# Typed graph attention with time features, residual and layer norms

A Trainium2 kernel in raw Bass, and a series of changes to it. Each change is traced through the code, then its result is given.

The kernel projects node rows to keys, values and queries, sorts the edges by owner through indirect stores, then scores, normalises and aggregates them for two edge directions before an output projection with two normalisations. In `scores` each turn n = 2 * i + h uses the buffer set `h`: gpsimd gathers rows, the tensor engine expands queries and time features, the scalar engine takes sines, the vector engine forms the scores and the sync queue spills rows. Inside a block, ordering between engines is by hand-written semaphores, mostly one per kind of event, whose counts in the loops name the turn. Many consecutive vector instructions that depend on each other go through `link`, which raises a chain semaphore and waits for it before the next instruction is issued.

## The inputs

The reference program's inputs, by name, type and shape:

~~~text
x: float32 [6250, 256]
src: int32 [200000]
dst: int32 [200000]
edge_attr_5: float32 [200000, 5]
node_type_19: int32 [6250]
L0_gnn_Wk: float32 [19, 256, 192]
L0_gnn_bk: float32 [19, 192]
L0_gnn_Wq: float32 [19, 256, 192]
L0_gnn_bq: float32 [19, 192]
L0_gnn_Wv: float32 [19, 256, 192]
L0_gnn_bv: float32 [19, 192]
L0_gnn_Wa: float32 [19, 512, 256]
L0_gnn_ba: float32 [19, 256]
L0_gnn_gamma: float32 [19, 256]
L0_gnn_beta: float32 [19, 256]
L0_gnn_w_time: float32 [32]
L0_gnn_b_time: float32 [32]
~~~

## The kernel

This version passes the check below. Parts that the changes do not touch are left out, as marked.

~~~python
import math
from contextlib import ExitStack
import numpy as np
import concourse.bass as bass
from concourse import mybir
F32 = mybir.dt.float32
BF16 = mybir.dt.bfloat16
I32 = mybir.dt.int32
ALU = mybir.AluOpType
ACT = mybir.ActivationFunctionType
AX = mybir.AxisListType.X
P = 128
MAGIC = 12582912.0
LOW = -1.0e38
PAD_LO = 128.0
LN_EPS = 1e-05
class Sizes:
    def __init__(self, x, dst, Wk, Wa, w_time):
        self.N, self.IN = x.shape
        self.E = dst.shape[0]
        self.T, _, self.PROJ = Wk.shape
        self.TD = w_time.shape[0]
# ... lines 23 to 42 left out
def chain(eng, sem, base=0):
    n = [0]
    def link(ins):
        n[0] += 1
        ins.then_inc(sem, 1)
        eng.wait_ge(sem, base + n[0])
    return link, n
def bc(ap, axis, count):
    shape = list(ap.shape)
    shape.insert(axis, count)
    return ap.unsqueeze(axis).broadcast_to(shape)
class Scope:
    held = []
    def __init__(self, nc, ctx, tag):
        self.nc, self.ctx, self.tag = nc, ctx, tag
    def sb(self, name, shape, dt=F32):
        return self.ctx.enter_context(self.nc.sbuf_tensor(f"{self.tag}_{name}", shape, dt))
    def pb(self, name, shape=(P, 512), dt=F32):
        return self.ctx.enter_context(self.nc.psum_tensor(f"{self.tag}_{name}", list(shape), dt))
    def sem(self, name):
        self.held.append(self.nc.alloc_semaphore(f"{self.tag}_{name}"))
# ... lines 64 to 76 left out
        def _(pool):
            link, _ = chain(pool, s_pool)
            link(nc.gpsimd.memset(k.ident[:], 0.0))
            link(nc.gpsimd.affine_select(out=k.ident[:], in_=k.ident[:], compare_op=ALU.not_equal, fill=1.0,
                                         base=0, pattern=[[-1, P]], channel_multiplier=1))
            link(nc.gpsimd.iota(k.ramp_i[:], pattern=[[1, P]], base=0, channel_multiplier=0))
        @block.vector
        def _(dve):
            link, _ = chain(dve, s_dve)
            dve.wait_ge(s_pool, 3)
            link(nc.vector.tensor_copy(k.ident_b[:], k.ident[:]))
            link(nc.vector.tensor_copy(k.ramp[:], k.ramp_i[:]))
            link(nc.vector.tensor_copy(k.ramp16[:], bc(k.ramp[:], 2, 16)))
def project(nc, k, S, x, ntype, Wk, bk, Wq, bq, Wv, bv, table):
    H, DK, PROJ, T, KC = S.H, S.DK, S.PROJ, S.T, S.KC
    TAIL = PROJ - (H - 1) * DK
    WN = 2 * PROJ + DK
    with ExitStack() as ctx:
        s = Scope(nc, ctx, "proj")
        W = s.sb("W", [P, KC, T, WN])
        Wqr = s.sb("Wqr", [P, KC, T, PROJ])
        B = s.sb("B", [T, WN])
# ... lines 99 to 115 left out
        def _(sp):
            for c in range(KC):
                r = slice(c * P, (c + 1) * P)
                sp.dma_start(W[:, c, :, 0:PROJ], Wv[:, r, :].rearrange("t p n -> p t n")).then_inc(s_w, 16)
                sp.dma_start(W[:, c, :, PROJ:2 * PROJ], Wk[:, r, :].rearrange("t p n -> p t n")).then_inc(s_w, 16)
                sp.dma_start(Wqr[:, c, :, :], Wq[:, r, :].rearrange("t p n -> p t n")).then_inc(s_w, 16)
            sp.dma_start(B[:, 0:PROJ], bv).then_inc(s_w, 16)
            sp.dma_start(B[:, PROJ:2 * PROJ], bk).then_inc(s_w, 16)
            sp.dma_start(Bqr[:], bq).then_inc(s_w, 16)
            def load(o, rows, n):
                sp.wait_ge(s_p, n)
                sp.dma_start(xr[0:rows, 0, :], x[bass.ds(o * P, rows), :]).then_inc(s_x, 16)
                sp.dma_start(ty[:, 0, 0:rows], bc(ntype[bass.ds(o * P, rows)], 0, P)).then_inc(s_x, 16)
                sp.wait_ge(s_pc, n + 1)
                sp.dma_start(table[bass.ds(o * P, rows), :], kv[0:rows, :]).then_inc(s_kv, 16)
            if full:
                with sp.Fori(0, full) as o:
                    load(o, P, o)
            load(full, S.LAST, full)
            sp.wait_ge(s_kv, 16 * S.NO)
        @block.gpsimd
        def _(pool):
            nc.gpsimd.iota(tid_i[:], pattern=[[0, 1]], base=0, channel_multiplier=1).then_inc(s_id, 1)
# ... lines 139 to 154 left out
            def tile(rows, n):
                dve.wait_ge(s_x, 32 * (n + 1))
                dve.wait_ge(s_p, n)
                nc.vector.tensor_scalar(oneT[:, 0:rows], ty[0:T, 0, 0:rows], tid[:, 0:1], None, ALU.is_equal)
                dve.wait_ge(s_xTc, n + 1)
                for t in range(T):
                    nc.vector.scalar_tensor_tensor(out=xm[:, t, :, 0:rows], in0=bc(ty[:, 0, 0:rows], 1, KC), scalar=float(t),
                                                   in1=xT[:, :, 0:rows], op0=ALU.is_equal, op1=ALU.mult).then_inc(s_m, 1)
# ... lines 163 to 167 left out
        def _(pe):
            pe.wait_ge(s_wq, 1)
            def tile(rows, n):
                pe.wait_ge(s_x, 32 * (n + 1))
                pe.wait_ge(s_xTc, n)
                for c in range(KC):
                    last = nc.tensor.transpose(pT[:, c * P:c * P + rows], xr[0:rows, 0, c * P:(c + 1) * P], k.ident[0:rows, 0:rows])
                last.then_inc(s_xT, 1)
                pe.wait_ge(s_pc, n)
                for t in range(T):
                    pe.wait_ge(s_m, n * T + t + 1)
                    for c in range(KC):
                        nc.tensor.matmul(pP[0:rows, 0:WN], xm[:, t, c, 0:rows], W[:, c, t, :], start=(t == 0 and c == 0), stop=False)
                nc.tensor.matmul(pP[0:rows, 0:WN], oneT[:, 0:rows], B[:], start=False, stop=True).then_inc(s_p, 1)
            if full:
                with pe.Fori(0, full) as o:
                    tile(P, o)
            tile(S.LAST, full)
        @block.scalar
        def _(act):
            def tile(o, rows, n):
                act.wait_ge(s_xT, n + 1)
                nc.scalar.activation(xT[:, :, 0:rows], pT[:, 0:KC * P].rearrange("p (c n) -> p c n", c=KC)[:, :, 0:rows], ACT.Copy).then_inc(s_xTc, 1)
                act.wait_ge(s_p, n + 1)
                act.wait_ge(s_kv, 16 * n)
                nc.scalar.activation(k.qs[0:rows, bass.ds(o * DK, DK)], pP[0:rows, 2 * PROJ:WN], ACT.Copy)
                nc.scalar.activation(kv[0:rows, :], pP[0:rows, 0:2 * PROJ], ACT.Copy).then_inc(s_pc, 1)
            act.wait_ge(s_wq, 1)
            if full:
                with act.Fori(0, full) as o:
                    tile(o, P, o)
            tile(full, S.LAST, full)
# ... lines 200 to 204 left out
def sort_edges(nc, k, S, src, dst, edge_attr, recs):
    CT, CE, REST, SG, NO, NT, REC = S.CT, S.CE, S.REST, S.SG, S.NO, S.NT, S.REC
    NG = CT // SG
# ... lines 208 to 222 left out
def count_owners(nc, k, S, src, dst, edge_attr, recs, raw, own, piece, ea, inval, ramp_hi, oh_lo, oh_hi, tri, sel, base):
    CT, CE, REST, SG, NO, NT, REC = S.CT, S.CE, S.REST, S.SG, S.NO, S.NT, S.REC
    NG = CT // SG
    TC = -(-NT // 4)
# ... lines 227 to 247 left out
        def _(sp):
            sp.wait_ge(s_c, 1)
            for d, a in enumerate((dst, src)):
                sp.dma_start(raw[:, d, 0:CE], a[0:CE * P].rearrange("(p c) -> p c", p=P)).then_inc(s_in, 16)
                if REST:
                    sp.dma_start(raw[0:REST, d, CE:CE + 1], a[CE * P:].unsqueeze(1)).then_inc(s_in, 16)
            sp.wait_ge(s_c, 2)
            sp.dma_start(ea[:, 0:CE, :], edge_attr[0:CE * P, :].rearrange("(p c) f -> p c f", p=P)).then_inc(s_ea, 16)
            if REST:
                sp.dma_start(ea[0:REST, CE, :], edge_attr[CE * P:, :]).then_inc(s_ea, 16)
            sp.wait_ge(s_c, 3)
            for d in range(2):
                r = recs[d].rearrange("(p c) f -> p c f", p=P)
                for n in range(8):
                    w = NT // 8
                    sp.dma_start(r[:, n * w:(n + 1) * w, :], padrec[:]).then_inc(s_pad, 16)
            sp.wait_ge(s_pad, 256)
            sp.wait_ge(s_ea, 32 if REST else 16)
        @block.gpsimd
        def _(pool):
            link, _ = chain(pool, s_prep)
            link(nc.gpsimd.iota(ramp_ti[:], pattern=[[1, NT]], base=0, channel_multiplier=0))
            link(nc.gpsimd.memset(ones[:], 1.0))
            link(nc.gpsimd.affine_select(out=triT[:], in_=ones[:], compare_op=ALU.is_gt, fill=0.0,
                                         base=0, pattern=[[1, P]], channel_multiplier=-1))
            link(nc.gpsimd.affine_select(out=tri[:], in_=ones[:], compare_op=ALU.is_gt, fill=0.0,
                                         base=0, pattern=[[-1, P]], channel_multiplier=1))
            link(nc.gpsimd.memset(sel[:], 0.0))
            v = sel[:].rearrange("r (d k) m -> r d k m", d=2)
            for off in (0, 16):
                for d in range(2):
                    link(nc.gpsimd.affine_select(out=v[:, d], in_=v[:, d], compare_op=ALU.not_equal, fill=1.0,
                                                 base=-off - 32 * d, pattern=[[-1, 16], [0, P]], channel_multiplier=1))
# ... lines 281 to 345 left out
def place_edges(nc, k, S, recs, raw, own, piece, ea, inval, ramp_hi, oh_lo, oh_hi, tri, sel, base):
    CT, SG, NO, NT, REC = S.CT, S.SG, S.NO, S.NT, S.REC
    NG, Q = CT // SG, S.SG // 4
    with ExitStack() as ctx:
# ... lines 350 to 409 left out
        def _(pe):
            for d in range(2):
                nc.tensor.matmul(pC[d][:, 0:NO], k.ident[:], base[:, d, :], start=True, stop=True).then_inc(s_cnt[d], 1)
            with pe.Fori(0, NG // 2) as i:
                for par in range(2):
# ... lines 415 to 420 left out
                    for q in range(Q):
# ... lines 422 to 434 left out
                        for t in range(4):
                            for d in range(2):
# ... lines 437 to 439 left out
                                nc.tensor.matmul(pC[d][:, 0:NO], oh_lo[:, par, d, :, 4 * q + t], oh_hi[:, par, d, :, 4 * q + t],
                                                 start=False, stop=True, skip_group_check=True).then_inc(s_cnt[d], 1)
                        last.then_inc(s_l, 1)
        @block.vector
        def _(dve):
            nc.vector.memset(piece_g[:], 0.0).then_inc(s_addr, 1)
            nc.vector.memset(slot[:], 0.0).then_inc(s_selr, 1)
            PER = 2 * 5
            with dve.Fori(0, NG // 2) as i:
                link, n_link = chain(dve, s_link, i * PER)
                for par in range(2):
                    g = 2 * i + par
                    dve.wait_ge(s_l, Q * g)
                    one_hots(nc, S, k, oh_lo, oh_hi, piece, ramp_hi, par, g * SG).then_inc(s_oh, 1)
                    dve.wait_ge(s_stage, 2 * g + 1)
                    for q in range(Q):
# ... lines 456 to 465 left out
                        nc.vector.tensor_tensor(prod[:, q % 2].rearrange("p (t d) o -> p t d o", d=2),
                                                pL[q % 2][:, 0:8 * NO].rearrange("p (t d o) -> p t d o", t=4, d=2),
                                                oh_hi[:, par, :, :, 4 * q:4 * q + 4].rearrange("p d o t -> p t d o"),
                                                ALU.mult).then_inc(s_selr, 1)
                        dve.wait_ge(s_selr, n + 2)
                        last = nc.vector.tensor_reduce(found[:, par, :, 4 * q:4 * q + 4].rearrange("p d t -> p t d"),
# ... lines 472 to 481 left out
        @block.gpsimd
        def _(pool):
            with pool.Fori(0, NG // 2) as i:
                for par in range(2):
                    pool.wait_ge(s_stage, 4 * i + 2 * par + 2)
                    pool.wait_ge(s_addr, 2 * i + par + 2)
                    pool.sem_inc(s_turn, 1)
                    for d in range(2):
                        for t in range(SG):
                            nc.gpsimd.indirect_dma_start(recs[d], bass.IndirectOffsetOnAxis(addr[:, par, d, t:t + 1], 0),
                                                         rec[:, par, d, t, :], None, bounds_check=P * NT - 1,
                                                         oob_is_err=False).then_inc(s_scat[par], 16)
            for par in range(2):
                pool.wait_ge(s_scat[par], (NG // 2) * 32 * SG)
def gather(nc, k, S, d, rec_d, table, spill, keys, att_d, w_time, b_time):
    NT, G, DK, PROJ, TD, H, REC, VW, ROW, NB = S.NT, S.G, S.DK, S.PROJ, S.TD, S.H, S.REC, S.VW, S.ROW, S.NB
    F3 = 3 * TD
    HF = G // 2 * F3
    QC = DK - TD
    with ExitStack() as ctx:
        s = Scope(nc, ctx, f"gather{d}")
        rec = s.sb("rec", [P, NT, REC])
        lo_i = s.sb("lo_i", [P, NT], I32)
        att = s.sb("att", [P, NB * 32, H])
        blk = s.sb("blk", [G * REC, G * F3])
        wb = s.sb("wb", [1, 2 * TD])
        bq = s.sb("bq", [1, F3])
        key = s.sb("key", [P, NB * 32])
        keyT = s.sb("keyT", [P, -(-NB * 32 // P), P])
        attT = s.sb("attT", [P, 2, 4, P])
        pT = s.pb("pT", [P, 4, P])
        with ExitStack() as ctx2:
            prepare(nc, k, S, Scope(nc, ctx2, f"prep{d}"), d, rec_d, keys, w_time, b_time, rec, lo_i, blk, wb, bq, key, keyT, att, pT)
        with ExitStack() as ctx2:
            scores(nc, k, S, Scope(nc, ctx2, f"score{d}"), d, table, spill, rec, blk, att)
        with ExitStack() as ctx2:
# ... lines 518 to 523 left out
            def _(pe):
                for n, bs in enumerate(loads):
                    if n >= 2:
                        pe.wait_ge(s_c, n - 1)
                    for j, b in enumerate(bs):
                        last = nc.tensor.transpose(pA[n % 2][:, j, :], att[:, b * 32:(b + 1) * 32, :].rearrange("p t h -> p (t h)"), k.ident[:])
                    last.then_inc(s_t, 1)
            @block.scalar
            def _(act):
                for n, bs in enumerate(loads):
                    act.wait_ge(s_t, n + 1)
                    if n >= 2:
                        act.wait_ge(s_o, 16 * (n - 1))
                    nc.scalar.activation(attT[:, n % 2, 0:len(bs), :], pA[n % 2][:, 0:len(bs), :], ACT.Copy).then_inc(s_c, 1)
            @block.sync
            def _(sp):
                v = att_d.rearrange("(b t) h e -> (t h) b e", t=32)
                for n, bs in enumerate(loads):
                    sp.wait_ge(s_c, n + 1)
                    if n:
                        sp.wait_ge(s_o, 16 * n)
                    sp.dma_start(v[:, bs[0]:bs[0] + len(bs), :], attT[:, n % 2, 0:len(bs), :]).then_inc(s_o, 16)
                sp.wait_ge(s_o, 16 * len(loads))
def prepare(nc, k, S, s, d, rec_d, keys, w_time, b_time, rec, lo_i, blk, wb, bq, key, keyT, att, pT):
    NT, G, TD, REC, NB = S.NT, S.G, S.TD, S.REC, S.NB
    F3 = 3 * TD
    NK = NB * 32 // P + (NB * 32 % P > 0)
# ... lines 551 to 553 left out
    def _(sp):
        sp.dma_start(rec[:], rec_d.rearrange("(p c) f -> p c f", p=P)).then_inc(s_r, 16)
        sp.dma_start(wb[:, 0:TD], w_time.unsqueeze(0)).then_inc(s_w, 16)
        sp.dma_start(wb[:, TD:2 * TD], b_time.unsqueeze(0)).then_inc(s_w, 16)
        sp.wait_ge(s_blk, 1)
        for t in range(G):
            for word, col in ((0, 1), (1, 0), (2, 2)):
                sp.dma_start(blk[t * REC + word:t * REC + word + 1, t * F3 + col * TD:t * F3 + (col + 1) * TD], wb[:, 0:TD]).then_inc(s_w, 16)
            sp.dma_start(blk[t * REC + 3:t * REC + 4, t * F3:(t + 1) * F3], bq[:]).then_inc(s_w, 16)
        for n in range(NK):
            w = min(P, NB * 32 - n * P)
            sp.wait_ge(s_c, n + 1)
            sp.dma_start(keys[n * P:n * P + w, :], keyT[0:w, n, :]).then_inc(s_ko, 16)
        sp.wait_ge(s_ko, 16 * NK)
        sp.wait_ge(s_w, 32 + 64 * G)
    @block.vector
    def _(dve):
        link, _ = chain(dve, s_dve)
        link(nc.vector.memset(blk[:], 0.0))
        dve.wait_ge(s_w, 32)
        link(nc.vector.tensor_scalar(wb[:, 0:2 * TD], wb[:, 0:2 * TD], 1.0 / (2 * math.pi), None, ALU.mult))
        nc.vector.tensor_scalar(bq[:].rearrange("p (a b) -> p a b", a=3), bc(wb[:, TD:2 * TD], 1, 3), 0.25, None, ALU.add).then_inc(s_blk, 1)
        link(nc.vector.memset(key[:], -1.0))
        nc.vector.memset(att[:], 0.0)
        dve.wait_ge(s_r, 16)
        link(nc.vector.tensor_copy(key[:, 0:NT], rec[:, :, 3]))
        nc.vector.tensor_scalar(rec[:, :, 3], rec[:, :, 3], 0.0, 1.0, ALU.mult, ALU.add).then_inc(s_key, 1)
        link(nc.vector.tensor_copy(lo_i[:], key[:, 0:NT]))
        link(nc.vector.tensor_scalar(lo_i[:], lo_i[:], P - 1, None, ALU.bitwise_and))
        link(nc.vector.tensor_scalar(k.lo[d][:], key[:, 0:NT], 0.0, PAD_LO, ALU.is_lt, ALU.mult))
        link(nc.vector.tensor_tensor(k.lo[d][:], k.lo[d][:], lo_i[:], ALU.add))
    @block.tensor
    def _(pe):
        pe.wait_ge(s_key, 1)
        for n in range(NK):
            w = min(P, NB * 32 - n * P)
            if n:
                pe.wait_ge(s_c, n)
            nc.tensor.transpose(pT[0:w, 0, :], key[:, n * P:n * P + w], k.ident[:]).then_inc(s_t, 1)
    @block.scalar
    def _(act):
        act.wait_ge(s_r, 16)
        act.wait_ge(s_key, 1)
        nc.scalar.activation(rec[:, :, 0:3], rec[:, :, 0:3], ACT.Ln, bias=1.0).then_inc(s_act, 1)
        for n in range(NK):
            w = min(P, NB * 32 - n * P)
            act.wait_ge(s_t, n + 1)
            nc.scalar.activation(keyT[0:w, n, :], pT[0:w, 0, :], ACT.Copy).then_inc(s_c, 1)
def scores(nc, k, S, s, d, table, spill, rec, blk, att):
    NT, G, DK, PROJ, TD, H, REC, VW, ROW = S.NT, S.G, S.DK, S.PROJ, S.TD, S.H, S.REC, S.VW, S.ROW
    F3 = 3 * TD
    HG = G // 2
    QC = DK - TD
    NI = NT // (2 * G)
# ... lines 608 to 630 left out
    word4 = rec[:].bitcast(I32)
    @block.gpsimd
    def _(pool):
        with pool.Fori(0, NI) as i:
            for h in range(2):
                pool.wait_ge(s_idx, 2 * i + h + 1)
                pool.wait_ge(s_att, 2 * i + h)
                pool.wait_ge(s_v[h], 32 * i)
                pool.sem_inc(s_turn, 1)
                for t in range(G):
                    nc.gpsimd.indirect_dma_start(row[h][:, t, 0:2 * PROJ], None, table,
                                                 bass.IndirectOffsetOnAxis(idx[h][:, t:t + 1], 0)).then_inc(s_g[h], 16)
    @block.sync
    def _(sp):
        with sp.Fori(0, NI) as i:
            for h in range(2):
                t0 = i * 2 * G + h * G
                sp.wait_ge(s_g[h], 16 * G * (i + 1))
                sp.dma_start(spill[:, bass.ds(t0, G), 0:PROJ], row[h][:, :, 0:PROJ]).then_inc(s_v[h], 16)
                sp.wait_ge(s_sin, 2 * i + h + 1)
                sp.dma_start(spill[:, bass.ds(t0, G), PROJ:VW], row[h][:, :, 2 * PROJ:ROW]).then_inc(s_v[h], 16)
        for h in range(2):
            sp.wait_ge(s_v[h], 32 * NI)
    @block.scalar
    def _(act):
        act.wait_ge(s_att, 2)
        with act.Fori(0, NI) as i:
            for h in range(2):
                n = 2 * i + h
                t0 = n * G
                act.wait_ge(s_g[h], 16 * G * i)
                nc.scalar.activation(idx[h][:], word4[:, bass.ds(t0, G), 4], ACT.Copy).then_inc(s_idx, 1)
                act.wait_ge(s_lt, n)
                nc.scalar.activation(logs[h][:, 0:G * REC], rec[:, bass.ds(t0, G), :].rearrange("p t f -> p (t f)"), ACT.Copy).then_inc(s_lg, 1)
                act.wait_ge(s_lt, n + 1)
                nc.scalar.activation(logT[h][:], pX[0:G * REC, 0:P], ACT.Copy).then_inc(s_ltc, 1)
                for u in range(2):
                    act.wait_ge(s_u[u], n + 1)
                    act.wait_ge(s_fr[u], n)
                    nc.scalar.activation(turns[:, u], pU[u][:], ACT.Copy, bias=MAGIC).then_inc(s_tu[u], 1)
                act.wait_ge(s_ot, n + 1)
                act.wait_ge(s_q, n)
                nc.scalar.activation(ohT[h][:], pO[:], ACT.Copy).then_inc(s_otc, 1)
                act.wait_ge(s_fr[1], n + 1)
                act.wait_ge(s_v[h], 32 * i)
                act.wait_ge(s_att, n)
                nc.scalar.activation(row[h][:, :, 2 * PROJ:ROW], frac[h][:, :, 0:2 * TD], ACT.Sin, scale=-2 * math.pi)
                nc.scalar.activation(eq[h][:], frac[h][:, :, 2 * TD:F3], ACT.Sin, scale=-2 * math.pi).then_inc(s_sin, 1)
    @block.tensor
    def _(pe):
        with pe.Fori(0, NI) as i:
            for h in range(2):
# ... lines 683 to 688 left out
                pe.wait_ge(s_ltc, n)
                nc.tensor.transpose(pX[:, 0:P], logs[h][:], k.ident[:]).then_inc(s_lt, 1)
                pe.wait_ge(s_ltc, n + 1)
                for u in range(2):
                    pe.wait_ge(s_fr[u], n)
                    nc.tensor.matmul(pU[u][:].rearrange("p t f -> p (t f)"), logT[h][:], blk[:, u * HG * F3:(u + 1) * HG * F3],
                                     start=True, stop=True).then_inc(s_u[u], 1)
                pe.wait_ge(s_oh, n + 1)
                pe.wait_ge(s_otc, n)
                for t in range(G):
                    last = nc.tensor.transpose(pO[:, t, :], oh[h][:, :, t], k.ident_b[:])
                last.then_inc(s_ot, 1)
                pe.wait_ge(s_otc, n + 1)
                pe.wait_ge(s_att, n)
                for t in range(G):
                    last = nc.tensor.matmul(pQ[h][:, t, :], ohT[h][:, t, :], k.qs[:, bass.ds(tiles[t] * DK, DK)], start=True, stop=True)
                last.then_inc(s_q, 1)
    @block.vector
    def _(dve):
        nc.vector.memset(logs[0][:], 0.0).then_inc(s_att, 1)
        nc.vector.memset(logs[1][:], 0.0).then_inc(s_att, 1)
        PER = 4
        with dve.Fori(0, NI) as i:
            link, n_link = chain(dve, s_link, i * PER)
            for h in range(2):
                n = 2 * i + h
                t0 = n * G
                dve.wait_ge(s_ot, n)
                nc.vector.tensor_tensor(oh[h][:], bc(k.lo[d][:, bass.ds(t0, G)], 1, P), k.ramp16[:, :, 0:G], ALU.is_equal).then_inc(s_oh, 1)
                dve.wait_ge(s_sin, n)
                for u in range(2):
                    dve.wait_ge(s_tu[u], n + 1)
                    nc.vector.scalar_tensor_tensor(out=frac[h][:, u * HG:(u + 1) * HG, :], in0=turns[:, u], scalar=MAGIC, in1=pU[u][:],
                                                   op0=ALU.subtract, op1=ALU.subtract).then_inc(s_fr[u], 1)
                dve.wait_ge(s_q, n + 1)
                dve.wait_ge(s_sin, n + 1)
                link(nc.vector.tensor_tensor(pQ[h][:, :, QC:DK], pQ[h][:, :, QC:DK], eq[h][:], ALU.add))
                dve.wait_ge(s_g[h], 16 * G * (i + 1))
                link(nc.vector.tensor_tensor(prod[:], row[h][:, :, PROJ:PROJ + H * DK].rearrange("p t (h f) -> p t h f", h=H),
                                             bc(pQ[h][:], 2, H), ALU.mult))
                nc.vector.tensor_reduce(att[:, bass.ds(t0, G), :], prod[:], op=ALU.add, axis=AX).then_inc(s_att, 1)
            assert n_link[0] == PER, n_link
def softmax(nc, k, S, d, att_d, keys, alpha_d):
    TP, SPn, H, NT2 = S.TP, S.SP, S.H, S.NT2
    C = TP * P
    SCALE = 1.0 / math.sqrt(S.DK)
    with ExitStack() as ctx:
        s = Scope(nc, ctx, f"soft{d}")
# ... lines 737 to 754 left out
        NIN = 1 + 2 * (SPn > 1)
        @block.sync
        def _(sp):
            kv = keys.rearrange("t e -> (t e)")
            sp.wait_ge(s_k, 1)
            sp.dma_start(key[:, 1:C + 1], kv[0:SPn * C].rearrange("(p c) -> p c", p=SPn)).then_inc(s_in, 16)
            if SPn > 1:
                with nc.allow_non_contiguous_dma(reason="one word of each partition"):
                    sp.dma_start(key[1:SPn, 0:1], kv[0:SPn * C].rearrange("(p c) -> p c", p=SPn)[0:SPn - 1, C - 1:C]).then_inc(s_in, 16)
                    sp.dma_start(key[0:SPn - 1, C + 1:C + 2], kv[0:SPn * C].rearrange("(p c) -> p c", p=SPn)[1:SPn, 0:1]).then_inc(s_in, 16)
            for h in range(H):
                sp.dma_start(a[:, h, :].rearrange("p (t e) -> p t e", e=P),
# ... lines 767 to 779 left out
        def _(pe):
            for f in range(3):
                pe.wait_ge(s_c, f + 1)
                nc.tensor.transpose(pE[0:H, f * P:f * P + SPn], ends[:, f, :], k.ident[0:SPn, 0:SPn]).then_inc(s_t, 1)
            for n in range(4):
                pe.wait_ge(s_c, 4 + n)
                nc.tensor.transpose(pE[0:H, 0:SPn], ends[:, 3, :], k.ident[0:SPn, 0:SPn]).then_inc(s_t, 1)
                pe.wait_ge(s_e, n + 1)
                src = carry[:, 0:SPn] if n % 2 == 0 else carry[:, 2:SPn + 2]
                nc.tensor.transpose(pF[0:SPn, 0:H], src, k.ident[0:H, 0:H]).then_inc(s_f, 1)
        @block.scalar
        def _(act):
            for h in range(H):
                act.wait_ge(s_sub, h + 1)
                nc.scalar.activation(a[:, h, :], a[:, h, :], ACT.Exp, scale=SCALE).then_inc(s_exp, 1)
        @block.vector
        def _(dve):
            link, _ = chain(dve, s_dve)
            link(nc.vector.memset(zero[:], 0.0))
            link(nc.vector.memset(key[:, 0:1], -2.0))
            nc.vector.memset(key[:, C + 1:C + 2], -2.0).then_inc(s_k, 1)
            dve.wait_ge(s_in, 16 * NIN)
            link(nc.vector.tensor_tensor(run[:], key[:, 1:C + 2], key[:, 0:C + 1], ALU.is_equal))
# ... lines 803 to 810 left out
            def scans(n, back, data0, src, dst, form, first, op0, op1):
# ... lines 812 to 817 left out
                edge = 0 if back else C - 1
                nc.vector.tensor_copy(ends[:, 3, :], dst[:, :, edge]).then_inc(s_c, 1)
                dve.wait_ge(s_t, 4 + n)
                nc.vector.tensor_tensor_scan(at(carry[:, 1:SPn + 1]), at(keep[:, form, 0:SPn]), at(pE[0:H, 0:SPn]), first, op0, op1).then_inc(s_e, 1)
# ... lines 822 to 833 left out
            for h in range(H):
                nc.vector.tensor_tensor(a[:, h, :], a[:, h, :], v[:, h, :], ALU.subtract).then_inc(s_sub, 1)
            dve.wait_ge(s_exp, H)
            scans(2, False, run[:, 0:C], a, m, 1, 0.0, ALU.mult, ALU.add)
            last_of_run(3)
            for h in range(H):
                link(nc.vector.tensor_scalar(v[:, h, :], v[:, h, :], 1e-16, None, ALU.add))
                link(nc.vector.reciprocal(v[:, h, :], v[:, h, :]))
                nc.vector.tensor_tensor(a[:, h, :], a[:, h, :], v[:, h, :], ALU.mult).then_inc(s_o, 1)
def aggregate(nc, k, S, d, spill, alpha_d):
    NT, G, DK, PROJ, TD, H, VW, NB, NT2, OUT = S.NT, S.G, S.DK, S.PROJ, S.TD, S.H, S.VW, S.NB, S.NT2, S.OUT
    NI = NT // (2 * G)
    with ExitStack() as ctx:
        s = Scope(nc, ctx, f"agg{d}")
        al = s.sb("al", [P, NT2, H])
        with ExitStack() as ctx2:
# ... lines 850 to 856 left out
            def _(sp):
                sp.dma_start(alT[:], alpha_d.rearrange("(b t) h e -> (t h) b e", t=32)).then_inc(s_i, 16)
            @block.tensor
            def _(pe):
                pe.wait_ge(s_i, 16)
                for n, bs in enumerate(loads):
                    if n >= 2:
                        pe.wait_ge(s_c, n - 1)
                    for j, b in enumerate(bs):
                        last = nc.tensor.transpose(pA[n % 2][:, j, :], alT[:, b, :], k.ident[:])
                    last.then_inc(s_t, 1)
            @block.scalar
            def _(act):
                for n, bs in enumerate(loads):
                    act.wait_ge(s_t, n + 1)
                    nc.scalar.activation(al[:, bs[0] * 32:(bs[-1] + 1) * 32, :].rearrange("p t h -> p (t h)"),
                                         pA[n % 2][:, 0:len(bs), :].rearrange("p b e -> p (b e)"), ACT.Copy).then_inc(s_c, 1)
            @block.vector
            def _(dve):
                if d == 0:
                    nc.vector.memset(k.acc[:], 0.0)
        with ExitStack() as ctx2:
# ... lines 879 to 887 left out
            def _(sp):
                with sp.Fori(0, NI) as i:
                    for h in range(2):
                        sp.wait_ge(s_p, (2 * i + h) * (G // 2))
                        sp.dma_start(row[h][:], spill[:, bass.ds((2 * i + h) * G, G), :]).then_inc(s_v[h], 16)
            @block.tensor
            def _(pe):
                nc.tensor.matmul(pS[0][:, 0, :], k.ident[:], k.acc[:, 0:VW], start=True, stop=True).then_inc(s_p, G // 2)
                with pe.Fori(0, NI) as i:
                    for h in range(2):
                        n = 2 * i + h
                        pe.wait_ge(s_w, n + 1)
                        for t in range(G):
                            if t % 2 == 0:
                                pe.wait_ge(s_add, n * G + t + 2)
                            last = nc.tensor.matmul(pS[t // 2 % 4][:, t % 2, :], oh[h][:, t, :], row[h][:, t, :], start=True, stop=True)
                            if t % 2:
                                last.then_inc(s_p, 1)
            @block.vector
            def _(dve):
                nc.vector.memset(mark[:], 0.0).then_inc(s_add, G)
                with dve.Fori(0, NI) as i:
                    for h in range(2):
                        n = 2 * i + h
                        t0 = n * G
                        _, tiles = nc.values_load_multi_w_load_instructions(
                            k.otile[d][0:1, bass.ds(t0, G)], engines=[nc.vector.engine], min_val=0, max_val=S.NO - 1,
                            skip_runtime_bounds_check_because="an owner's tile")
                        dve.wait_ge(s_p, n * (G // 2))
                        nc.vector.tensor_tensor(oh[h][:], bc(k.lo[d][:, bass.ds(t0, G)], 2, P), bc(k.ramp[:], 1, G), ALU.is_equal)
                        dve.wait_ge(s_v[h], 16 * (i + 1))
                        r = row[h][:, :, 0:H * DK].rearrange("p t (h f) -> p t h f", h=H)
                        nc.vector.tensor_tensor(r, r, bc(al[:, bass.ds(t0, G), :], 3, DK), ALU.mult).then_inc(s_w, 1)
                        for t in range(G):
                            if t % 2 == 0:
                                dve.wait_ge(s_p, (n + 1) * (G // 2) + t // 2 + 1)
                            dve.wait_ge(s_add, (n + 1) * G + t)
                            o = k.acc[:, bass.ds(tiles[t] * VW, VW)]
                            nc.vector.tensor_tensor(o, o, pS[t // 2 % 4][:, t % 2, :], ALU.add).then_inc(s_add, 1)
def output(nc, k, S, x, ntype, Wa, ba, gamma, beta, out):
    T, OUT, IN, KC = S.T, S.OUT, S.IN, S.KC
    OC = OUT // P
    full = S.NO - 1
    with ExitStack() as ctx:
        s = Scope(nc, ctx, "out")
        W = s.sb("W", [P, OC, T, IN])
        W2 = s.sb("W2", [P, T, IN])
        B = s.sb("B", [T, 3, IN])
        tid_i = s.sb("tid_i", [T, 1], I32)
        tid = s.sb("tid", [T, 1])
        xr = s.sb("xr", [P, IN])
        ty = s.sb("ty", [P, P], I32)
        aT = s.sb("aT", [P, OC, P])
        am = s.sb("am", [P, T, OC, P])
        oneT = s.sb("oneT", [T, P])
        y = s.sb("y", [P, IN])
        z = s.sb("z", [P, IN])
        sq = s.sb("sq", [P, IN])
        st = s.sb("st", [P, 8])
        pT, pP, pG = s.pb("pT"), s.pb("pP"), s.pb("pG")
        s_w, s_w2, s_id, s_wr, s_x, s_aT, s_aTc, s_m, s_p, s_y, s_o, s_link, s_q, s_sq = [
# ... lines 949 to 951 left out
        def _(sp):
            for c in range(OC):
                sp.dma_start(W[:, c], Wa[:, c * P:(c + 1) * P, :].rearrange("t p n -> p t n")).then_inc(s_w, 16)
            for j, b in enumerate((ba, gamma, beta)):
                sp.dma_start(B[:, j, :], b).then_inc(s_w, 16)
            for c in range(OC):
                sp.wait_ge(s_wr, c)
                sp.dma_start(W2[:], Wa[:, OUT + c * P:OUT + (c + 1) * P, :].rearrange("t p n -> p t n")).then_inc(s_w2, 16)
            def tile(rows, o):
                sp.wait_ge(s_y, o)
                sp.dma_start(xr[0:rows, :], x[bass.ds(o * P, rows), :]).then_inc(s_x, 16)
                sp.dma_start(ty[:, 0:rows], bc(ntype[bass.ds(o * P, rows)], 0, P)).then_inc(s_x, 16)
                sp.wait_ge(s_y, o + 1)
                sp.dma_start(out[bass.ds(o * P, rows), :], z[0:rows, :]).then_inc(s_o, 16)
            if full:
                with sp.Fori(0, full) as o:
                    tile(P, o)
            tile(S.LAST, full)
            sp.wait_ge(s_o, 16 * S.NO)
        @block.gpsimd
        def _(pool):
            nc.gpsimd.iota(tid_i[:], pattern=[[0, 1]], base=0, channel_multiplier=1).then_inc(s_id, 1)
        @block.tensor
        def _(pe):
            def tile(rows, o):
                pe.wait_ge(s_aTc, o)
                pe.wait_ge(s_y, o)
                for c in range(OC):
                    last = nc.tensor.transpose(pT[:, c * P:(c + 1) * P], k.cur_acc[:, c * P:(c + 1) * P], k.ident[:])
                last.then_inc(s_aT, 1)
                for t in range(T):
                    pe.wait_ge(s_m, o * T + t + 1)
                    for c in range(OC):
                        nc.tensor.matmul(pP[0:rows, 0:IN], am[:, t, c, 0:rows], W[:, c, t, :], start=(t == 0 and c == 0), stop=False)
                nc.tensor.matmul(pP[0:rows, 0:IN], oneT[:, 0:rows], B[:, 0, :], start=False, stop=True)
                nc.tensor.matmul(pG[0:rows, 0:2 * IN], oneT[:, 0:rows], B[:, 1:3, :].rearrange("t a n -> t (a n)"),
                                 start=True, stop=True).then_inc(s_p, 1)
            def staged(rows, o):
                pe.wait_ge(s_q, o + 1)
                tile(rows, o)
            pe.wait_ge(s_wr, OC)
            if full:
                with pe.Fori(0, full) as o:
                    staged(P, o)
            staged(S.LAST, full)
        @block.scalar
        def _(act):
            def tile(rows, o):
                act.wait_ge(s_aT, o)
                nc.scalar.activation(k.cur_acc[:], k.acc[:, bass.ds(o * OUT, OUT)], ACT.Copy).then_inc(s_q, 1)
                act.wait_ge(s_aT, o + 1)
                act.wait_ge(s_m, o * T)
                nc.scalar.activation(aT[:], pT[:, 0:OC * P].rearrange("p (c n) -> p c n", c=OC), ACT.Copy).then_inc(s_aTc, 1)
                for r in range(2):
                    act.wait_ge(s_sq, 4 * o + 2 * r + 1)
                    nc.scalar.activation(st[0:rows, 5:6], st[0:rows, 4:5], ACT.Sqrt).then_inc(s_sq, 1)
            if full:
                with act.Fori(0, full) as o:
                    tile(P, o)
            tile(S.LAST, full)
        @block.vector
        def _(dve):
            link, _ = chain(dve, s_link)
            dve.wait_ge(s_w, 16 * (OC + 3))
            dve.wait_ge(s_id, 1)
            link(nc.vector.tensor_copy(tid[:], tid_i[:]))
            for c in range(OC):
                dve.wait_ge(s_w2, 16 * (c + 1))
                nc.vector.tensor_tensor(W[:, c], W[:, c], W2[:], ALU.add).then_inc(s_wr, 1)
            PER = 19
            def tile(rows, o):
                link, n_link = chain(dve, s_link, 1 + o * PER)
                dve.wait_ge(s_x, 32 * (o + 1))
                link(nc.vector.tensor_scalar(oneT[:, 0:rows], ty[0:T, 0:rows], tid[:, 0:1], None, ALU.is_equal))
                dve.wait_ge(s_aTc, o + 1)
                for t in range(T):
                    nc.vector.scalar_tensor_tensor(out=am[:, t, :, 0:rows], in0=bc(ty[:, 0:rows], 1, OC), scalar=float(t),
                                                   in1=aT[:, :, 0:rows], op0=ALU.is_equal, op1=ALU.mult).then_inc(s_m, 1)
                dve.wait_ge(s_p, o + 1)
                R = slice(0, rows)
                link(nc.vector.tensor_tensor(y[R, :], xr[R, :], pP[R, 0:IN], ALU.add))
                def normalise(dst_, r):
                    link(nc.vector.tensor_reduce(st[R, 0:1], y[R, :], op=ALU.add, axis=AX))
                    link(nc.vector.tensor_scalar(st[R, 1:2], st[R, 0:1], 1.0 / IN, None, ALU.mult))
                    link(nc.vector.tensor_scalar(y[R, :], y[R, :], st[R, 1:2], None, ALU.subtract))
                    link(nc.vector.tensor_tensor(sq[R, :], y[R, :], y[R, :], ALU.mult))
                    link(nc.vector.tensor_reduce(st[R, 3:4], sq[R, :], op=ALU.add, axis=AX))
                    nc.vector.tensor_scalar(st[R, 4:5], st[R, 3:4], 1.0 / IN, LN_EPS, ALU.mult, ALU.add).then_inc(s_sq, 1)
                    dve.wait_ge(s_sq, 4 * o + 2 * r + 2)
                    link(nc.vector.reciprocal(st[R, 6:7], st[R, 5:6]))
                    return nc.vector.tensor_scalar(dst_[R, :], y[R, :], st[R, 6:7], None, ALU.mult)
                link(normalise(y, 0))
                link(nc.vector.tensor_tensor(y[R, :], y[R, :], pG[R, 0:IN], ALU.mult))
                link(nc.vector.tensor_tensor(y[R, :], y[R, :], pG[R, IN:2 * IN], ALU.add))
                link(nc.vector.tensor_tensor(y[R, :], y[R, :], xr[R, :], ALU.add))
                dve.wait_ge(s_o, 16 * o)
                link(normalise(z, 1))
                nc.vector.tensor_copy(st[R, 7:8], st[R, 6:7]).then_inc(s_y, 1)
                assert n_link[0] == PER, n_link
            if full:
                with dve.Fori(0, full) as o:
                    tile(P, o)
            tile(S.LAST, full)
class Kept:
    pass
def gnn_resnorm(nc, x, src, dst, edge_attr_5, node_type_19, Wk, bk, Wq, bq, Wv, bv, Wa, ba, gamma, beta, w_time, b_time, out):
    Scope.held = []
    S = Sizes(x, dst, Wk, Wa, w_time)
    recs = [nc.dram_tensor(f"recs{d}", [P * S.NT, S.REC], F32, kind="Internal").ap() for d in range(2)]
    table = nc.dram_tensor("table", [S.N, 2 * S.PROJ], F32, kind="Internal").ap()
    spill = [nc.dram_tensor(f"spill{d}", [P, S.NT, S.VW], F32, kind="Internal").ap() for d in range(2)]
    keys = [nc.dram_tensor(f"keys{d}", [S.NT2, P], F32, kind="Internal").ap() for d in range(2)]
    att = [nc.dram_tensor(f"att{d}", [S.NT2, S.H, P], F32, kind="Internal").ap() for d in range(2)]
    alpha = [nc.dram_tensor(f"alpha{d}", [S.NT2, S.H, P], F32, kind="Internal").ap() for d in range(2)]
    with ExitStack() as ctx:
# ... lines 1067 to 1078 left out
        sort_edges(nc, k, S, src, dst, edge_attr_5, recs)
        Scope.retire(nc)
        for d in range(2):
            gather(nc, k, S, d, recs[d], table, spill[d], keys[d], att[d], w_time, b_time)
            softmax(nc, k, S, d, att[d], keys[d], alpha[d])
            Scope.retire(nc)
        k.acc = s.sb("acc", [P, S.NO * S.OUT])
        k.cur_acc = s.sb("cur_acc", [P, S.OUT])
        for d in range(2):
            aggregate(nc, k, S, d, spill[d], alpha[d])
            Scope.retire(nc)
        output(nc, k, S, x, node_type_19, Wa, ba, gamma, beta, out)
        Scope.retire(nc)
_INS = ["x", "src", "dst", "edge_attr_5", "node_type_19", "L0_gnn_Wk", "L0_gnn_bk", "L0_gnn_Wq", "L0_gnn_bq", "L0_gnn_Wv",
        "L0_gnn_bv", "L0_gnn_Wa", "L0_gnn_ba", "L0_gnn_gamma", "L0_gnn_beta", "L0_gnn_w_time", "L0_gnn_b_time"]
def kernel(**inputs):
# ... lines 1095 to 1098 left out
    for name in _INS:
        a = np.ascontiguousarray(inputs[name])
        arrays[f"in_{name}"] = a
        args.append(nc.dram_tensor(f"in_{name}", a.shape, mybir.dt.from_np(a.dtype), kind="ExternalInput").ap())
    out = nc.dram_tensor("out_x", inputs["x"].shape, F32, kind="ExternalOutput").ap()
# ... lines 1104 to 1107 left out
~~~

## The check

Each version is built for the chip and then run in the instruction-level simulator with its race detector on. The run must end, and the outputs must be finite and agree with the reference within bounds. A version can fail by a data race (a PSUM bank conflict among them), a semaphore race, a deadlock, NaN or inf, wrong values, a read of memory that it has not written, or a refusal by the build. The simulator fills memory that was never written with NaN and refuses most reads of bytes that still belong to an earlier tile.

## Change 1, to the kernel above

~~~diff
--- before.py
+++ after.py
@@ -507,7 +507,7 @@
         wb = s.sb("wb", [1, 2 * TD])
         bq = s.sb("bq", [1, F3])
         key = s.sb("key", [P, NB * 32])
-        keyT = s.sb("keyT", [P, -(-NB * 32 // P), P])
+        keyT = s.sb("keyT", [P, 4, P])
         attT = s.sb("attT", [P, 2, 4, P])
         pT = s.pb("pT", [P, 4, P])
         with ExitStack() as ctx2:
@@ -563,7 +563,7 @@
         for n in range(NK):
             w = min(P, NB * 32 - n * P)
             sp.wait_ge(s_c, n + 1)
-            sp.dma_start(keys[n * P:n * P + w, :], keyT[0:w, n, :]).then_inc(s_ko, 16)
+            sp.dma_start(keys[n * P:n * P + w, :], keyT[0:w, n % 4, :]).then_inc(s_ko, 16)
         sp.wait_ge(s_ko, 16 * NK)
         sp.wait_ge(s_w, 32 + 64 * G)
     @block.vector
@@ -580,6 +580,7 @@
         nc.vector.tensor_scalar(rec[:, :, 3], rec[:, :, 3], 0.0, 1.0, ALU.mult, ALU.add).then_inc(s_key, 1)
         link(nc.vector.tensor_copy(lo_i[:], key[:, 0:NT]))
         link(nc.vector.tensor_scalar(lo_i[:], lo_i[:], P - 1, None, ALU.bitwise_and))
+        link(nc.vector.tensor_scalar(keyT[:].rearrange("p a b -> p (a b)")[:, 0:1], key[:, 0:1], 0.0, None, ALU.mult))
         link(nc.vector.tensor_scalar(k.lo[d][:], key[:, 0:NT], 0.0, PAD_LO, ALU.is_lt, ALU.mult))
         link(nc.vector.tensor_tensor(k.lo[d][:], k.lo[d][:], lo_i[:], ALU.add))
     @block.tensor
@@ -593,12 +594,14 @@
     @block.scalar
     def _(act):
         act.wait_ge(s_r, 16)
-        act.wait_ge(s_key, 1)
+        act.wait_ge(s_dve, 7)
         nc.scalar.activation(rec[:, :, 0:3], rec[:, :, 0:3], ACT.Ln, bias=1.0).then_inc(s_act, 1)
         for n in range(NK):
             w = min(P, NB * 32 - n * P)
             act.wait_ge(s_t, n + 1)
-            nc.scalar.activation(keyT[0:w, n, :], pT[0:w, 0, :], ACT.Copy).then_inc(s_c, 1)
+            if n >= 4:
+                act.wait_ge(s_ko, 16 * (n - 3))
+            nc.scalar.activation(keyT[0:w, n % 4, :], pT[0:w, 0, :], ACT.Copy).then_inc(s_c, 1)
 def scores(nc, k, S, s, d, table, spill, rec, blk, att):
     NT, G, DK, PROJ, TD, H, REC, VW, ROW = S.NT, S.G, S.DK, S.PROJ, S.TD, S.H, S.REC, S.VW, S.ROW
     F3 = 3 * TD
@@ -1018,7 +1021,7 @@
             for c in range(OC):
                 dve.wait_ge(s_w2, 16 * (c + 1))
                 nc.vector.tensor_tensor(W[:, c], W[:, c], W2[:], ALU.add).then_inc(s_wr, 1)
-            PER = 19
+            PER = 23
             def tile(rows, o):
                 link, n_link = chain(dve, s_link, 1 + o * PER)
                 dve.wait_ge(s_x, 32 * (o + 1))
@@ -1047,6 +1050,8 @@
                 dve.wait_ge(s_o, 16 * o)
                 link(normalise(z, 1))
                 nc.vector.tensor_copy(st[R, 7:8], st[R, 6:7]).then_inc(s_y, 1)
+                while n_link[0] < PER:
+                    link(nc.vector.tensor_copy(st[R, 7:8], st[R, 6:7]))
                 assert n_link[0] == PER, n_link
             if full:
                 with dve.Fori(0, full) as o:
~~~

The change makes `keyT` a four-slot ring guarded by `s_ko`, adds a linked vector write to its first column, moves the scalar engine's wait from `s_key` to `s_dve`, and pads the chain in `output`. Two things are to be checked: whether `s_ko` at `16 * (n - 3)` proves that the store of slot `n % 4` has finished, and whether `s_dve` at 7 proves the `keyT` write complete.

Store n on the sync queue waits for `s_c` at n + 1 and goes out with `.then_inc(s_ko, 16)`; the loop waits for `s_ko` only after its end, at `16 * NK`. The new scalar wait first runs at n = 4, once `NK` exceeds four slots. Stores 0 to 3 may then all be in flight, worth up to 64 on `s_ko`. The Trainium skill's DMA page says that a transfer's engines finish independently and that two transfers sharing a semaphore can fill each other's count. So 16 can be reached by parts of stores 1 to 3 while store 0 still reads slot 0, which the scalar copy then overwrites.

The links before the `keyT` write are `blk`, `wb`, `key`, the copy into `key`, `lo_i` and its mask: six. The write is the seventh, so `s_dve` at 7 does prove it.

A second fault is in `output`: the first padding copy rewrites `st[R, 7:8]` with no wait after the `s_y` copy. `output` is called after both `gather` calls, so the semaphore race on `s_ko` is met first.

Verdict: it fails with a semaphore race.

Result: the version failed with a semaphore race.

~~~text
SemaphoreRace: Activation (I-2282) waits for semaphore $108 prep0_ko >= 16, which can be met by SP (I-2187) (incremented it to 16) and also by SP (I-2193) (incremented it to 64): on hardware the wait may pass after either.
~~~

## Change 2, to the kernel above

~~~diff
--- before.py
+++ after.py
@@ -634,7 +634,7 @@
         with pool.Fori(0, NI) as i:
             for h in range(2):
                 pool.wait_ge(s_idx, 2 * i + h + 1)
-                pool.wait_ge(s_att, 2 * i + h)
+                pool.wait_ge(s_att, 2 * i + h + 1)
                 pool.wait_ge(s_v[h], 32 * i)
                 pool.sem_inc(s_turn, 1)
                 for t in range(G):
~~~

The change raises by one the count of `s_att` for which the gpsimd queue waits in `scores` before it gathers into `row[h]`. Two things are to be checked: whether `s_att` can reach `2 * i + h + 1` without the gather that waits for it, and whether every read of the earlier contents of `row[h]` is over when the gather starts.

Write n for `2 * i + h`. The two memsets of `logs` bring `s_att` to 2, and the `tensor_reduce` of turn m brings it to m + 3. A wait for n + 1 is therefore met at once in turns 0 and 1, and afterwards by the reduce of turn n - 2. That turn needs gather n - 2, which is ahead on the same gpsimd queue. It also needs `s_q` and `s_sin` at n - 1, whose instructions wait for `s_att` at n - 2 and for spills of turn n - 4. All of these precede gather n, so no circle closes.

`row[h]` was last filled in turn n - 2. The vector product that reads it is linked, so it has finished before the reduce is issued, and `s_att` at n + 1 covers it. The other readers are the two spills, which add 32 a turn to `s_v[h]`; `pool.wait_ge(s_v[h], 32 * i)` stands for all of them, since the next spill needs the new gather. The sines write columns from `2 * PROJ` up, outside the gathered `0:2 * PROJ`.

Verdict: it passes the check.

Result: the version passed the check.

## Change 3, to the kernel above

~~~diff
--- before.py
+++ after.py
@@ -673,7 +673,7 @@
                 nc.scalar.activation(ohT[h][:], pO[:], ACT.Copy).then_inc(s_otc, 1)
                 act.wait_ge(s_fr[1], n + 1)
                 act.wait_ge(s_v[h], 32 * i)
-                act.wait_ge(s_att, n)
+                act.wait_ge(s_att, n + 1)
                 nc.scalar.activation(row[h][:, :, 2 * PROJ:ROW], frac[h][:, :, 0:2 * TD], ACT.Sin, scale=-2 * math.pi)
                 nc.scalar.activation(eq[h][:], frac[h][:, :, 2 * TD:F3], ACT.Sin, scale=-2 * math.pi).then_inc(s_sin, 1)
     @block.tensor
~~~

The change raises by one the count of `s_att` for which the scalar engine waits in `scores` before its two `ACT.Sin` activations. Two things are to be checked: whether the vector engine can bring `s_att` to `n + 1` without the sines of turn `n`, and whether `row[h]` and `eq[h]` are no longer being read for an earlier turn when the sines overwrite them.

The two memsets of `logs` give `s_att` the value 2, and the reduce of turn m raises it to m + 3, so n + 1 stands for the reduce of turn n - 2; turns 0 and 1 are served by the memsets. That reduce needs `s_sin` at n - 1, which the sines of turn n - 2 raise, earlier on the scalar queue. The scalar engine has also just waited for `s_fr[1]` at n + 1, whose `frac` instruction is issued on the vector queue behind the reduces of turns n - 2 and n - 1. Nothing in this needs the sines of turn n.

The sines overwrite `row[h][:, :, 2 * PROJ:ROW]` and `eq[h]`, last used in turn n - 2. The add that reads `eq[h]` and the product that reads `row[h]` are both linked, so both have finished before that turn's reduce is issued, and the count covers them. The two spills of each earlier turn of the same `h` are covered by `act.wait_ge(s_v[h], 32 * i)`, since the next spill needs the gather of turn n, which itself waits for that count. The gather of turn n writes only columns `0:2 * PROJ`, which are disjoint.

Verdict: it passes the check.

Result: the version passed the check.

## Change 4, on top of change 3

~~~diff
--- before.py
+++ after.py
@@ -634,7 +634,7 @@
         with pool.Fori(0, NI) as i:
             for h in range(2):
                 pool.wait_ge(s_idx, 2 * i + h + 1)
-                pool.wait_ge(s_att, 2 * i + h)
+                pool.wait_ge(s_att, 2 * i + h + 1)
                 pool.wait_ge(s_v[h], 32 * i)
                 pool.sem_inc(s_turn, 1)
                 for t in range(G):
@@ -699,7 +699,7 @@
                     last = nc.tensor.transpose(pO[:, t, :], oh[h][:, :, t], k.ident_b[:])
                 last.then_inc(s_ot, 1)
                 pe.wait_ge(s_otc, n + 1)
-                pe.wait_ge(s_att, n)
+                pe.wait_ge(s_att, n + 1)
                 for t in range(G):
                     last = nc.tensor.matmul(pQ[h][:, t, :], ohT[h][:, t, :], k.qs[:, bass.ds(tiles[t] * DK, DK)], start=True, stop=True)
                 last.then_inc(s_q, 1)
@@ -707,27 +707,33 @@
     def _(dve):
         nc.vector.memset(logs[0][:], 0.0).then_inc(s_att, 1)
         nc.vector.memset(logs[1][:], 0.0).then_inc(s_att, 1)
-        PER = 4
-        with dve.Fori(0, NI) as i:
-            link, n_link = chain(dve, s_link, i * PER)
-            for h in range(2):
-                n = 2 * i + h
-                t0 = n * G
-                dve.wait_ge(s_ot, n)
-                nc.vector.tensor_tensor(oh[h][:], bc(k.lo[d][:, bass.ds(t0, G)], 1, P), k.ramp16[:, :, 0:G], ALU.is_equal).then_inc(s_oh, 1)
-                dve.wait_ge(s_sin, n)
-                for u in range(2):
-                    dve.wait_ge(s_tu[u], n + 1)
-                    nc.vector.scalar_tensor_tensor(out=frac[h][:, u * HG:(u + 1) * HG, :], in0=turns[:, u], scalar=MAGIC, in1=pU[u][:],
-                                                   op0=ALU.subtract, op1=ALU.subtract).then_inc(s_fr[u], 1)
-                dve.wait_ge(s_q, n + 1)
-                dve.wait_ge(s_sin, n + 1)
-                link(nc.vector.tensor_tensor(pQ[h][:, :, QC:DK], pQ[h][:, :, QC:DK], eq[h][:], ALU.add))
-                dve.wait_ge(s_g[h], 16 * G * (i + 1))
-                link(nc.vector.tensor_tensor(prod[:], row[h][:, :, PROJ:PROJ + H * DK].rearrange("p t (h f) -> p t h f", h=H),
-                                             bc(pQ[h][:], 2, H), ALU.mult))
-                nc.vector.tensor_reduce(att[:, bass.ds(t0, G), :], prod[:], op=ALU.add, axis=AX).then_inc(s_att, 1)
-            assert n_link[0] == PER, n_link
+        def features(n, h):
+            dve.wait_ge(s_ot, n)
+            nc.vector.tensor_tensor(oh[h][:], bc(k.lo[d][:, bass.ds(n * G, G)], 1, P), k.ramp16[:, :, 0:G], ALU.is_equal).then_inc(s_oh, 1)
+            dve.wait_ge(s_sin, n)
+            for u in range(2):
+                dve.wait_ge(s_tu[u], n + 1)
+                nc.vector.scalar_tensor_tensor(out=frac[h][:, u * HG:(u + 1) * HG, :], in0=turns[:, u], scalar=MAGIC, in1=pU[u][:],
+                                               op0=ALU.subtract, op1=ALU.subtract).then_inc(s_fr[u], 1)
+        def score(n, h, turn):
+            link, _ = chain(dve, s_link, n * 2)
+            dve.wait_ge(s_q, n + 1)
+            dve.wait_ge(s_sin, n + 1)
+            link(nc.vector.tensor_tensor(pQ[h][:, :, QC:DK], pQ[h][:, :, QC:DK], eq[h][:], ALU.add))
+            dve.wait_ge(s_g[h], 16 * G * (turn + 1))
+            link(nc.vector.tensor_tensor(prod[:], row[h][:, :, PROJ:PROJ + H * DK].rearrange("p t (h f) -> p t h f", h=H),
+                                         bc(pQ[h][:], 2, H), ALU.mult))
+            nc.vector.tensor_reduce(att[:, bass.ds(n * G, G), :], prod[:], op=ALU.add, axis=AX).then_inc(s_att, 1)
+        features(0, 0)
+        if NI > 1:
+            with dve.Fori(0, NI - 1) as i:
+                features(2 * i + 1, 1)
+                score(2 * i, 0, i)
+                features(2 * i + 2, 0)
+                score(2 * i + 1, 1, i)
+        features(2 * NI - 1, 1)
+        score(2 * NI - 2, 0, NI - 1)
+        score(2 * NI - 1, 1, NI - 1)
 def softmax(nc, k, S, d, att_d, keys, alpha_d):
     TP, SPn, H, NT2 = S.TP, S.SP, S.H, S.NT2
     C = TP * P
~~~

The change splits the vector loop of `scores` into `features` and `score`, runs `features` one turn ahead, and raises the gpsimd and tensor waits on `s_att` by one. Two things are to be checked: whether `features` of the next turn can finish while `score` of the current turn is outstanding, and whether `s_att` at `n + 1` proves `row[h]`, `eq[h]` and `pQ[h]` free for reuse.

The vector order is now `features` of turn n + 1, then `score` of turn n. These `features` wait for `s_ot` and `s_sin` at n + 1 and `s_tu[u]` at n + 2. On those paths the tensor matmuls into `pQ[h]` and the sines of turn n wait for `s_att` at n + 1. Since `score` of turn m leaves `s_att` at m + 3, that is `score` of turn n - 2, issued before `features` of turn n. The `turns` of n + 1 need the `pU` matmuls behind `s_fr[u]` at n + 1, from `features` of turn n, and the scalar engine's `idx` copy needs gather n - 1. `score` of turn n is in none of them.

The gather, the sines and the matmuls of turn n all wait for `s_att` at n + 1. In turn n - 2 the add reads `eq[h]` and the product reads `row[h]` and `pQ[h]`; both are linked from base `n * 2`, two per turn, and finished before the reduce that counts. Spills of `row[h]` are covered by `s_v[h]` at `32 * i`, `oh[h]` by `s_ot` and `frac[h]` by `s_sin`.

Verdict: it passes the check.

Result: the version passed the check.
